# A change to a kernel

A Trainium2 kernel in raw Bass. Each change is traced through the code before it is run; then its result is given, and at the end why.

## The inputs

From the reference program:

~~~python
kernel_name = 'mk_gnn_resnorm_d1_gnn_r8_62d724'
~~~

The reference program's inputs, by name, type and shape:

~~~text
x: float32 [8192, 256]
src: int32 [131072]
dst: int32 [131072]
edge_attr_64: float32 [131072, 64]
L0_gnn_w_e: float32 [64, 256]
L0_gnn_b_e: float32 [256]
L0_gnn_w1: float32 [256, 256]
L0_gnn_b1: float32 [256]
L0_gnn_w2: float32 [256, 256]
L0_gnn_b2: float32 [256]
L0_gnn_bn1_g: float32 [256]
L0_gnn_bn1_b: float32 [256]
L0_gnn_in_w: float32 [768, 256]
L0_gnn_in_b: float32 [768]
L0_gnn_out_w: float32 [256, 256]
L0_gnn_out_b: float32 [256]
L0_gnn_bn2_g: float32 [256]
L0_gnn_bn2_b: float32 [256]
L0_gnn_m_w1: float32 [256, 512]
L0_gnn_m_b1: float32 [512]
L0_gnn_m_w2: float32 [512, 256]
L0_gnn_m_b2: float32 [256]
L0_gnn_bn3_g: float32 [256]
L0_gnn_bn3_b: float32 [256]
~~~

## The kernel

This version passes the check below. Parts that the changes do not touch are left out, as marked.

~~~python
from contextlib import ExitStack
import concourse.bass as bass
from concourse import mybir
fp32 = mybir.dt.float32
f32r = mybir.dt.float32r
i32 = mybir.dt.int32
ALU = mybir.AluOpType
ACT = mybir.ActivationFunctionType
AX = mybir.AxisListType
N, C, E, ED = 8192, 256, 131072, 64
H, NPG = 4, 32
DH = C // H
CC = C // 128
P = 128
TG = 8
GE = TG * P
NG = E // GE
PG = TG // 2
NP = NG * PG
IT = 32
GI = NG // IT
TI = GI * PG // 2
ND = NP // 2
NB = N // IT
NX = 8
NM = 8
NEA = 3
AHEAD = 3
XB = 16
XB_ROWS = N // XB // P
XB_PAIR = XB * PG + 16
SLACK = 1
# ... lines 33 to 38 stand in the diff
NODE_TURNS = 13
LAST = {
    ND - 3: ((IT - 2, 0),),
    ND - 2: ((IT - 2, 1),),
    ND - 1: ((IT - 2, 4),),
    ND: ((IT - 2, 5), (IT - 2, 6), (IT - 2, 7), (IT - 2, 8)),
    ND + 1: ((IT - 2, 14),),
    ND + 2: ((IT - 1, 3), (IT - 1, 0), (IT - 1, 1), (IT - 2, 9), (IT - 1, 4), (IT - 2, 10),
# ... lines 47 to 53 left out
EA_PE = XB_PAIR // PG + 1
# ... lines 55 to 64 left out
def gnn_layer(nc, t, out):
    k = Kept()
    k.t, k.out = t, out
    k.sum_dram = nc.dram_tensor("sum_dram", (N, C), fp32, kind="Internal").ap()
    k.oT_dram = nc.dram_tensor("oT_dram", (IT, P, CC, NB), fp32, kind="Internal").ap()
    k.xb_dram = nc.dram_tensor("xb_dram", (N, C), fp32, kind="Internal").ap()
    with ExitStack() as ctx:
        def sb(name, shape, dt=fp32):
            return ctx.enter_context(nc.sbuf_tensor(name, shape, dt))
        k.bank = [ctx.enter_context(nc.psum_tensor(f"bank{n}", [P, 512], fp32)) for n in range(6)]
        k.EA, k.G = k.bank[0:4], k.bank[4]
# ... lines 76 to 89 stand in the diff
        k.be_rows, k.be_hl = sb("be_rows", [P, C]), sb("be_hl", [P, C], f32r)
        k.be_ones = sb("be_ones", [P, P], f32r)
        k.xrow = sb("xrow", [P, 2, XB_ROWS, C])
        k.iwT, k.owT = sb("iwT", [P, CC, 3 * C]), sb("owT", [P, CC, C])
        k.w1, k.w2 = sb("w1", [P, CC, C]), sb("w2", [P, CC, C])
# ... lines 95 to 102 stand in the diff
        k.vn = sb("vn", [P, 2, C])
        k.dif, k.probT = sb("dif", [P, 2 * H, NPG]), sb("probT", [P, 2 * H, P])
        k.ex = k.prob = k.dif
        k.mx, k.sm, k.rs = sb("mx", [P, 2 * H]), sb("sm", [P, 2 * H]), sb("rs", [P, 2 * H])
        k.oT = sb("oT", [P, NOT, CC, NB])
        k.h1, k.z = sb("h1", [P, CC, NB]), sb("z", [P, CC, NB])
        k.o = k.h1
        k.h2 = sb("h2", [P, 4, NB])
        k.xn = sb("xn", [P, 2, 2, C])
        k.y = k.xn
        k.dst_g = k.h2[:, :, :].rearrange("p c n -> p (c n)").bitcast(i32)
        k.dst_p = k.oT[:, 0:2, :, :].rearrange("p a c (g t) -> p (a c g) t", t=TG).bitcast(i32)
        k.gammas = k.xn[:, :, :, :].rearrange("p a b c -> p (a b) c")[:, 0:3, :]
        k.r = k.y[:, 0, :, :]
        k.stats, k.mv = sb("stats", [P, 2, 6]), sb("mv", [P, 2, 2])
        k.logv, k.root = sb("logv", [P, 2]), sb("root", [P, 2])
        k.rstd, k.fix = sb("rstd", [P, 2]), sb("fix", [P, 2])
        program(nc, k)
# ... lines 121 to 127 stand in the diff
        s_src, s_src2, s_dstg, s_dstp = (sem(f"s_{n}_loaded") for n in (
            "src", "src_rest", "dst_groups", "dst_tiles"))
        s_we, s_vec, s_in, s_ow, s_w1, s_w2, s_m1, s_m2, s_gam = (
            sem(f"s_{n}_loaded") for n in ("we", "vectors", "in_w", "out_w", "w1", "w2",
                                           "m1", "m2", "gammas"))
        s_ber = sem("s_be_rows_loaded")
        s_xrow = [sem(f"s_x_part_{n}") for n in range(2)]
        s_xadd, s_xbst = sem("s_be_added"), [sem(f"s_xb_stored_{n}") for n in range(2)]
        s_ident, s_set, s_own = sem("s_ident"), sem("s_banks_set"), sem("s_setup_chain")
        s_base, s_baseT = sem("s_base_made"), sem("s_base_spread")
        s_scaled, s_fold, s_c0, s_mc = (sem(n) for n in ("s_weights_scaled", "s_v_bias_folded",
                                                         "s_c0_made", "s_m1_c0"))
        s_bias, s_spread = sem("s_biases_made"), sem("s_base_copied")
# ... lines 141 to 151 stand in the diff
        s_sc, s_dif, s_exp, s_prob, s_soft = (sem(n) for n in (
            "s_scores", "s_scores_shifted", "s_exp", "s_probs", "s_softmax_chain"))
        s_av, s_oc = sem("s_attention_out"), sem("s_attention_out_copied")
        s_ost = [sem(f"s_oT_stored_{n}") for n in range(NOT)]
        s_p1, s_h1, s_p2, s_o, s_z = (sem(n) for n in ("s_w1_product", "s_h1", "s_w2_product",
                                                       "s_out_made", "s_z"))
        s_p3, s_h2, s_p4 = sem("s_m1_product"), sem("s_h2"), sem("s_m2_product")
        s_xn = [sem(f"s_x_rows_{n}") for n in range(2)]
        s_r, s_st, s_mv, s_log, s_root, s_rs, s_y = (sem(n) for n in (
            "s_row", "s_stats", "s_variance", "s_log_variance", "s_root", "s_rstd_chain", "s_y"))
        s_out = [sem(f"s_out_stored_{n}") for n in range(2)]
        s_go = sem("s_general_go")
        g = General(sem)
# ... lines 165 to 168 left out
        def _(sp):
            def load_ea(n):
                if n >= NEA:
                    sp.wait_ge(s_prod, 2 * (n - NEA) + 2)
                sp.dma_start(ea[:, n % NEA, :], t["ea"][n, :, :]).then_inc(s_ea[n % NEA], 16)
# ... lines 174 to 179 left out
            def preload(i):
                if i >= 2:
                    sp.wait_ge(s_pre[i % 2], 16 * (i // 2))
                sp.dma_start(aggT[:, :, i * NB:(i + 1) * NB],
                             t["xT"][i, :, :, :]).then_inc(s_pre[i % 2], 16)
            sp.dma_start(k.srcs[:, 0:8 * TG], t["srcs"][:, 0:8 * TG]).then_inc(s_src, 16)
            sp.dma_start(k.dst_g[:, :], t["dst_g"]).then_inc(s_dstg, 16)
            load_ea(0)
            sp.dma_start(k.dst_p[:, :, :], t["dst_p"]).then_inc(s_dstp, 16)
            sp.dma_start(k.srcs[:, 8 * TG:], t["srcs"][:, 8 * TG:]).then_inc(s_src2, 16)
            load_ea(1)
            load_xT(0)
            for i in range(AHEAD):
# ... lines 193 to 201 left out
            for turn in range(TURNS):
                i, p = turn // TI, turn % TI
                if turn % 2 == 1 and turn // 2 + 2 < NG:
# ... lines 205 to 212 left out
                if p == 3 and i + AHEAD < IT:
                    preload(i + AHEAD)
# ... lines 215 to 240 left out
            with sp.If(sp.value_load(k.bad_i[0:1, 0:1], min_val=0, max_val=1) > 0):
                stored()
                sp.sem_inc(s_go, 1)
                general_sync(nc, k, g, sp)
            stored()
        @block.gpsimd
        def _(pool):
            nc.gpsimd.memset(ident[:, :], 0.0).then_inc(s_ident, 1)
            pool.wait_ge(s_ident, 1)
# ... lines 250 to 256 stand in the diff
            for q in range(NP):
                if q == 0:
                    pool.wait_ge(s_src, 16)
                if q == 8 * PG:
                    pool.wait_ge(s_src2, 16)
                if q == XB_PAIR:
                    for n in range(2):
                        pool.wait_ge(s_xbst[n], 16 * (XB // 2))
                if NX <= q < XB_PAIR:
                    pool.wait_ge(s_seed, q - NX + 1)
                if q >= XB_PAIR and q % 2 == 0:
                    pool.wait_ge(s_prod, q // 2 - 2)
                for n in range(2):
                    at = 2 * q + n
                    pool.indirect_dma_start(
                        xg[:, q % NX, n * C:(n + 1) * C], None,
                        t["x"] if q < XB_PAIR else k.xb_dram[:, :],
                        bass.IndirectOffsetOnAxis(k.srcs[:, at:at + 1], 0)
                    ).then_inc(s_xg[q % NX], 16)
            with pool.If(pool.value_load(k.bad_i[0:1, 0:1], min_val=0, max_val=1) > 0):
# ... lines 277 to 279 left out
        def _(act):
# ... lines 281 to 286 left out
            act.dma_start(k.owT[:, :, :], t["out_w"]).then_inc(s_ow, 16)
            act.dma_start(k.w1[:, :, :], t["w1"]).then_inc(s_w1, 16)
            act.dma_start(k.w2[:, :, :], t["w2"]).then_inc(s_w2, 16)
            act.dma_start(k.m1[:, :, :], t["m1"]).then_inc(s_m1, 16)
            act.dma_start(k.m2[:, :, :], t["m2"]).then_inc(s_m2, 16)
            def seed(q):
                act.wait_ge(s_xg[q % NX], 32 * (q // NX + 1))
# ... lines 294 to 305 stand in the diff
            def biased(to, of, bias, func):
                for c in range(CC):
                    ins = nc.scalar.activation(to[:, c, :], of[:, c * NB:(c + 1) * NB], func,
                                               bias=bias[:, c:c + 1])
                return ins
            def attention(i, step):
                if step == 4:
                    if i == 0:
                        act.wait_ge(s_vec, 16)
                    biased(k.kT, X[0], vecT[:, V_INB + 2:V_INB + 4], ACT.Identity)
                    biased(k.qT, X[2], vecT[:, V_INB:V_INB + 2], ACT.Identity).then_inc(s_qc, 1)
                if step == 6:
                    act.wait_ge(s_dif, i + 1)
                    nc.scalar.activation(k.ex[:, :, :], k.dif[:, :, :], ACT.Exp,
                                         scale=DH ** -0.5).then_inc(s_exp, 1)
                if step == 9:
                    if i == IT - 1:
                        act.wait_ge(s_v, i + 1)
                    nc.scalar.copy(k.vn[:, :, :].rearrange("p b c -> p (b c)"),
                                   X[1 if i < 2 else 0][:, :]
                                   ).then_inc(s_vc, 1)
                if step == 11:
# ... lines 328 to 331 left out
                    nc.scalar.copy(k.oT[:, i % NOT, :, :].rearrange("p c n -> p (c n)"), X[1][:, :]
                                   ).then_inc(s_oc, 1)
            def node(j, step):
                A, B, L, M, D = (X[1], X[1], X[1], X[2], X[2]) if j < IT - 1 else (
                    EA[0], EA[1], EA[2], EA[0], EA[1])
                if step == 1:
                    if j >= IT - 2:
                        act.wait_ge(s_p1, j + 1)
                    biased(k.h1, A, vecT[:, V_B1:V_B1 + 2], ACT.Relu).then_inc(s_h1, 1)
# ... lines 341 to 350 left out
                if step in (7, 8):
                    half = step - 7
                    if j >= IT - 3:
                        act.wait_ge(s_p3, 2 * j + half + 1)
                    biased(k.h2[:, 2 * half:2 * half + 2, :], (L, M)[half],
                           k.mb1[:, 2 * half:2 * half + 2], ACT.Relu).then_inc(s_h2, 1)
# ... lines 357 to 364 left out
                                         ).then_inc(s_root, 1)
            seed(0)
            seed(1)
            for turn in range(TURNS):
                a, b = 2 * turn, 2 * turn + 1
                for q in (a + 2, b + 2):
                    if q < NP:
# ... lines 372 to 378 stand in the diff
                if turn % 2 == 0 and EA_PE <= n < NG:
                    act.wait_ge(s_ea[n % NEA], 16 * (n // NEA + 1))
                for i, step in heads_in(turn):
                    attention(i, step)
                for j, step in nodes_in(turn):
                    node(j, step)
            with act.If(act.value_load(k.bad_i[0:1, 0:1], min_val=0, max_val=1) > 0):
                act.wait_ge(s_go, 1)
                general_scalar(nc, k, g, act)
        @block.vector
        def _(dve):
            made = [0]
            def step_of(ins):
                ins.then_inc(s_own, 1)
# ... lines 393 to 401 stand in the diff
            dve.wait_ge(s_ber, 16)
            step_of(nc.vector.tensor_scalar(k.be_hl[:, :], k.be_rows[:, :], 0.0, None, ALU.mult))
            settle()
            for row in (0, 32):
                nc.vector.tensor_scalar(k.be_ones[row:row + 1, :], ident[row:row + 1, :], 0.0, 1.0,
                                        ALU.mult, ALU.add)
            step_of(nc.vector.tensor_copy(k.be_hl[0:1, :], k.be_rows[0:1, :]))
            settle()
# ... lines 410 to 441 stand in the diff
                    dve.wait_ge(s_ow, 16)
                    dve.wait_ge(s_w2, 16)
                    dve.wait_ge(s_m2, 16)
                    for n, (w, blocks) in enumerate(((k.w2, CC), (k.owT, CC), (k.m2, 4))):
                        ins = nc.vector.scalar_tensor_tensor(
                            w[:, :, :], w[:, :, :], BN_SCALE,
                            k.gammas[:, n:n + 1, :].to_broadcast([P, blocks, C]),
# ... lines 449 to 451 left out
                    for n, v in enumerate((V_G1, V_G2, V_G3)):
                        ins = nc.vector.tensor_scalar(s12[:, 2 * n:2 * n + 2], vecT[:, v:v + 2],
                                                      BN_SCALE, None, ALU.mult)
                    step_of(ins)
                if turn == FOLD_TURN:
                    settle()
                    nc.vector.tensor_tensor(s12[:, 6:8], s12[:, 0:2], s12[:, 2:4], ALU.add)
# ... lines 459 to 462 left out
                    step_of(nc.vector.tensor_tensor(k.c3[:, :], vecT[:, V_A1:V_A1 + 2],
                                                    vecT[:, V_A2:V_A2 + 2], ALU.add))
                    settle()
                    step_of(nc.vector.tensor_tensor(k.c0[:, :], k.c0[:, :], k.fold[:, :], ALU.add))
                    settle()
                    step_of(nc.vector.tensor_tensor(k.c0[:, :], k.c0[:, :], k.c3[:, :], ALU.add))
                    settle()
                    dve.wait_ge(s_fold, 1)
                    nc.vector.tensor_tensor(k.c0[:, :], k.c0[:, :], X[1][:, 0:2], ALU.add
                                            ).then_inc(s_c0, 1)
                    dve.wait_ge(s_c0, 1)
                    step_of(nc.vector.tensor_tensor(k.c3[:, :], k.c0[:, :],
                                                    vecT[:, V_MB2:V_MB2 + 2], ALU.add))
                    settle()
                    step_of(nc.vector.tensor_tensor(k.c3[:, :], k.c3[:, :], s12[:, 4:6], ALU.mult))
                    settle()
                    nc.vector.tensor_tensor(k.c3[:, :], k.c3[:, :], vecT[:, V_A3:V_A3 + 2],
                                            ALU.add)
                if turn == BIAS_TURN:
# ... lines 482 to 492 stand in the diff
                nc.vector.tensor_tensor(
                    part, k.be_rows[:, :].unsqueeze(1).to_broadcast([P, XB_ROWS, C]), part, ALU.add).then_inc(s_xadd, 1)
# ... lines 495 to 507 stand in the diff
                        dve.wait_ge(s_pre[m], 16)
# ... lines 509 to 518 stand in the diff
                if step == 5:
                    dve.wait_ge(s_sc, i + 1)
                    for g in quarter:
                        ins = nc.vector.tensor_reduce(k.mx[g, :], scores[g, :, g], AX.X, ALU.max)
                    ins.then_inc(s_soft, 1)
                    dve.wait_ge(s_soft, 4 * i + 1)
                    for g in quarter:
                        ins = nc.vector.tensor_tensor(
                            k.dif[g, :, :], scores[g, :, g],
# ... lines 528 to 535 stand in the diff
                    nc.vector.reciprocal(k.rs[:, :], k.sm[:, :]).then_inc(s_soft, 1)
                    dve.wait_ge(s_soft, 4 * i + 3)
                    nc.vector.tensor_tensor(k.prob[:, :, :], k.ex[:, :, :],
                                            k.rs[:, :].unsqueeze(2).to_broadcast([P, 2 * H, NPG]),
                                            ALU.mult).then_inc(s_soft, 1)
                    dve.wait_ge(s_soft, 4 * i + 4)
                    for g in quarter:
                        ins = nc.vector.transpose(k.probT[g, :, g], k.prob[g, :, :])
                    ins.then_inc(s_prob, 1)
            def node(j, step):
                B, D = (X[1], X[2]) if j < IT - 1 else (EA[1], None)
                row = k.y[:, j % 2, :, :]
                if step == 4:
# ... lines 549 to 552 left out
                    for c in range(CC):
                        ins = nc.vector.scalar_tensor_tensor(
                            k.o[:, c, :], k.xT[:, j % NXT, c, :], s12[:, 6 + c:7 + c],
                            B[:, c * NB:(c + 1) * NB], ALU.mult, ALU.add)
                    ins.then_inc(s_o, 1)
                if step == 9 and j == IT - 1:
                    dve.wait_ge(s_xn[j % 2], 16 * (j // 2 + 1))
                    for b in range(2):
                        dve.wait_ge(s_p4, IT + b)
                        nc.vector.tensor_tensor(row[:, b, :], EA[1 + 2 * b][:, 0:C], row[:, b, :],
                                                ALU.add).then_inc(s_r, 1)
                        dve.wait_ge(s_r, IT + b)
                        nc.vector.bn_stats(k.stats[:, b, :], row[:, b, :]).then_inc(s_st, 1)
# ... lines 566 to 568 left out
                elif step == 9:
                    dve.wait_ge(s_p4, j + 1)
                    dve.wait_ge(s_xn[j % 2], 16 * (j // 2 + 1))
                    nc.vector.tensor_tensor(row.rearrange("p b c -> p (b c)"), D[:, :],
                                            row.rearrange("p b c -> p (b c)"), ALU.add).then_inc(s_r, 1)
                if step == 10 and j < IT - 1:
                    dve.wait_ge(s_r, j + 1)
                    for b in range(2):
                        ins = nc.vector.bn_stats(k.stats[:, b, :], row[:, b, :])
# ... lines 578 to 582 left out
                if step == 11:
# ... lines 584 to 588 left out
                    nc.vector.scalar_tensor_tensor(k.fix[:, :], var, LN_EPS, k.fix[:, :],
                                                   ALU.add, ALU.mult).then_inc(s_rs, 1)
                    dve.wait_ge(s_rs, 3 * j + 2)
                    nc.vector.scalar_tensor_tensor(k.rstd[:, :], k.fix[:, :], 1.5, k.root[:, :],
                                                   ALU.add, ALU.mult).then_inc(s_rs, 1)
                    dve.wait_ge(s_rs, 3 * j + 3)
                    for b in range(2):
                        ins = nc.vector.tensor_scalar(row[:, b, :], row[:, b, :],
                                                      k.mv[:, b, 0:1], k.rstd[:, b:b + 1],
                                                      ALU.subtract, ALU.mult)
                    ins.then_inc(s_y, 1)
            add_be(0)
# ... lines 601 to 609 stand in the diff
                        add_agg(n - 2)
                    if n < XB:
                        add_be(n)
                    if n < NG:
                        make_onehot(n)
                weights(turn)
                for i, step in heads_in(turn):
                    attention(i, step)
                for j, step in nodes_in(turn):
                    node(j, step)
            with dve.If(dve.value_load(k.bad_i[0:1, 0:1], min_val=0, max_val=1) > 0):
# ... lines 621 to 623 left out
        def _(pe):
            def product(to, blocks, stationary, moving, start=True, stop=True, skip=False):
                for c in range(blocks):
                    ins = nc.tensor.matmul(to, stationary(c), moving(c),
                                           start=start and c == 0, stop=stop and c == blocks - 1,
                                           skip_group_check=skip)
                return ins
            pe.wait_ge(s_ident, 2)
            for b in EA:
                for n in range(4):
                    ins = nc.tensor.matmul(b[:, n * P:(n + 1) * P], ident[:, :], ident[:, :],
# ... lines 635 to 643 stand in the diff
                n, h = d // 2, d % 2
                if h == 0 and n < EA_PE:
                    pe.wait_ge(s_ea[n % NEA], 16 * (n // NEA + 1))
                pe.wait_ge(s_seed, 2 * d + 2)
                if 2 * d < XB_PAIR:
                    for tile in range(4):
                        nc.tensor.matmul(
                            EA[(2 * d + tile // 2) % 4][:, tile % 2 * C:(tile % 2 + 1) * C],
                            k.be_ones[:, :], k.be_hl[:, :], start=False, stop=True,
                            skip_group_check=True)
                for two in range(2):
                    for pair in range(2):
                        rows = slice(pair * ED, (pair + 1) * ED)
                        at = (2 * h + two) * P
                        ins = nc.tensor.matmul(EA[(2 * d + pair) % 4][:, two * C:(two + 1) * C],
                                               ea[rows, n % NEA, at:at + P], k.we[rows, :],
                                               start=False, stop=True,
# ... lines 661 to 678 stand in the diff
                for c in range(CC):
                    ins = nc.tensor.transpose(G[:, c * P:(c + 1) * P],
                                              k.agg[:, c * P:(c + 1) * P], ident[:, :])
                ins.then_inc(s_aggT, 1)
            def weights(turn):
                if turn == FOLD_TURN:
                    pe.wait_ge(s_scaled, 1)
                    pe.wait_ge(s_vec, 16)
                    pe.wait_ge(s_oc, 2)
                    for b in range(CC):
                        ins = product(X[1][:, b:b + 1], CC,
# ... lines 690 to 692 left out
                if turn == BIAS_TURN:
                    pe.wait_ge(s_c0, 1)
                    pe.wait_ge(s_m1, 16)
                    for b in range(4):
                        ins = product(X[1][:, 4 + b:5 + b], CC,
# ... lines 698 to 700 left out
            def attention(i, step):
                xT = k.xT[:, i % NXT, :, :]
                if step in (2, 3):
# ... lines 704 to 707 left out
                    for n, b in ((1, 0),) if step == 2 else ((1, 1), (0, 0), (0, 1)):
                        if i == 0 and step == 2:
                            pe.wait_ge(s_in, 16)
                            pe.wait_ge(s_spread, 1)
# ... lines 712 to 716 left out
                        product((X[2], X[0])[n][:, b * NB:(b + 1) * NB], CC,
                                lambda c: k.iwT[:, c, o:o + P], lambda c: xT[:, c, :])
                if step == 5:
                    pe.wait_ge(s_qc, i + 1)
                    for b in range(2):
                        row = slice(b * P, (b + 1) * P)
                        for h in range(H):
                            at, c = DH * (h % 2), h // 2
                            col = (2 * b + c) * P
                            ins = nc.tensor.matmul(X[2 * (h % 2)][:, col:col + P],
                                                   k.qT[at:at + DH, c, row], k.kT[at:at + DH, c, row],
                                                   start=True, stop=True)
                    ins.then_inc(s_sc, 1)
                if step in (7, 8) and i >= 2:
# ... lines 731 to 733 left out
                    ins = product(X[0][:, b * C:(b + 1) * C], CC,
# ... lines 735 to 738 left out
                if step == 12:
                    if i == 1:
                        pe.wait_ge(s_oc, 1)
                    for b in range(2):
                        ins = product(X[1][:, b * C:(b + 1) * C], CC,
# ... lines 744 to 746 left out
                if step == 10:
# ... lines 748 to 752 left out
                    for b in range(2):
                        for h in range(H):
                            at, col = DH * (h % 2), h // 2 * NB + b * P
                            ins = nc.tensor.matmul(X[1][at:at + DH, col:col + P],
# ... lines 757 to 760 left out
            def node(j, step):
                A, B, L, M, D = (X[1], X[1], X[1], X[2], X[2]) if j < IT - 1 else (
                    EA[0], EA[1], EA[2], EA[0], EA[1])
                if step == 0:
# ... lines 765 to 769 left out
                    pe.wait_ge(s_added, min(GI * (j + 1) + SLACK, NG))
                    for b in range(CC):
                        ins = product(A[:, b * NB:(b + 1) * NB], CC,
                                      lambda c: k.w1[:, c, b * P:(b + 1) * P],
                                      lambda c: aggT[:, c, j * NB:(j + 1) * NB])
                    ins.then_inc(s_p1, 1)
                def from_attention(b, start=True):
                    product(B[:, b * NB:(b + 1) * NB], CC,
# ... lines 778 to 780 left out
                def from_edges(b):
                    return product(B[:, b * NB:(b + 1) * NB], CC,
                                   lambda c: k.w2[:, c, b * P:(b + 1) * P],
                                   lambda c: k.h1[:, c, :], start=False, skip=j == IT - 1)
                def second_layer(b):
                    row = slice(b * P, (b + 1) * P)
                    to = D[:, b * C:(b + 1) * C]
                    product(to, 4, lambda c: k.h2[:, c, row], lambda c: k.m2[:, c, :], stop=False)
                    for c in range(CC):
                        ins = nc.tensor.matmul(to[:, c * P:(c + 1) * P], k.z[:, c, row],
                                               ident[:, :], start=False, stop=c == CC - 1)
# ... lines 792 to 806 left out
                if step in (6, 7):
                    half = step - 6
                    if half == 0:
                        pe.wait_ge(s_o, j + 1)
                    if j >= IT - 2 and half == 1:
                        pe.wait_ge(s_r, IT - 2)
                    for b in range(2):
                        col = (2 * half + b) * P
                        ins = product((L, M)[half][:, b * NB:(b + 1) * NB], CC,
                                      lambda c: k.m1[:, c, col:col + P], lambda c: k.o[:, c, :])
                    ins.then_inc(s_p3, 1)
                if step == 9 and j == IT - 1:
                    half = EA[1], EA[3]
                    pe.wait_ge(s_z, IT)
                    for b in range(2):
                        for c in range(CC):
                            nc.tensor.matmul(half[b][:, c * P:(c + 1) * P],
                                             k.z[:, c, b * P:(b + 1) * P], ident[:, :],
                                             start=c == 0, stop=False, skip_group_check=True)
                    for two in range(2):
                        pe.wait_ge(s_h2, 2 * IT - 1 + two)
                        for b in range(2):
                            for c in (2 * two, 2 * two + 1):
                                ins = nc.tensor.matmul(half[b][:, 0:C],
# ... lines 831 to 833 left out
                            if two == 1:
# ... lines 835 to 842 left out
            for turn in range(TURNS):
                if turn < ND:
                    products(turn)
                if turn % 2 == 1 and 3 <= turn <= 2 * NG + 1:
                    sum_group(turn // 2 - 1)
                if turn % 2 == 0 and 4 <= turn < 2 * NG + 4:
# ... lines 849 to 854 left out
            with pe.If(pe.value_load(k.bad_i[0:1, 0:1], min_val=0, max_val=1) > 0):
                pe.wait_ge(s_go, 1)
                general_tensor(nc, k, g, pe)
class General:
    TILES, BLOCKS = E // P, N // P
    def __init__(self, sem):
        self.init, self.load, self.x, self.rows, self.store = (sem(n) for n in (
            "s_init", "s_tile_loaded", "s_x_rows_g", "s_sum_rows", "s_rows_stored"))
        self.below, self.we, self.dst, self.T, self.featT, self.prod = (sem(n) for n in (
            "s_below", "s_we_g", "s_dst_cast", "s_tile_transposed", "s_featT", "s_product"))
        self.msg, self.sum, self.new, self.chain, self.free = (sem(n) for n in (
            "s_msg", "s_summed", "s_rows_new", "s_general_chain", "s_tile_free"))
        self.turn, self.block, self.blockT, self.placed, self.wl = (sem(n) for n in (
            "s_general_turn", "s_block_loaded", "s_block_transposed", "s_block_placed",
            "s_we_rows"))
        self.nl, self.p1, self.h1, self.p2, self.o, self.z = (sem(n) for n in (
            "s_g_loaded", "s_g_w1", "s_g_h1", "s_g_w2", "s_g_out", "s_g_z"))
        self.p3, self.h2, self.p4, self.norm, self.y, self.out = (sem(n) for n in (
            "s_g_m1", "s_g_h2", "s_g_m2", "s_g_norm", "s_g_y", "s_g_stored"))
        self.log, self.root = sem("s_g_log"), sem("s_g_root")
    @staticmethod
    def buffers(k):
        b = Kept()
        rows = k.xg
        b.rows_x, b.rows_s, b.msg = rows[:, 0, 0:C], rows[:, 0, C:2 * C], rows[:, 1, 0:C]
# ... lines 880 to 883 left out
        b.src_i, b.dst_i, b.to_i = (k.dst_g[:, n:n + 1] for n in range(3))
        return b
def general_sync(nc, k, g, sp):
# ... lines 887 to 894 left out
    with sp.Fori(0, g.TILES) as n:
        sp.wait_ge(g.free, n + 1)
        for to, of in ((b.src_i, t["src"]), (b.dst_i, t["dst"])):
            sp.dma_start(to, of[bass.ds(n * P, P)].rearrange("(p a) -> p a", a=1)
                         ).then_inc(g.load, 16)
        sp.dma_start(b.feat, t["edge_attr"][bass.ds(n * P, P), :]).then_inc(g.load, 16)
    sp.wait_ge(g.store, 16 * g.TILES)
    with sp.Fori(0, g.BLOCKS) as n:
        sp.wait_ge(g.placed, n + 1)
        sp.dma_start(b.block_rows, k.sum_dram[bass.ds(n * P, P), :]).then_inc(g.block, 16)
    x_blocks = t["x"].rearrange("(i b p) c -> i p b c", b=2, p=P)
    out_blocks = k.out.rearrange("(i b p) c -> i p b c", b=2, p=P)
    with sp.Fori(0, IT) as j:
        sp.wait_ge(g.out, 16 * j + 16)
        sp.dma_start(k.xT[:, 0, :, :], t["xT"][bass.ds(j, 1), :, :, :].rearrange(
            "a p c n -> (a p) c n")).then_inc(g.nl, 16)
        sp.dma_start(k.oT[:, 0, :, :], k.oT_dram[bass.ds(j, 1), :, :, :].rearrange(
            "a p c n -> (a p) c n")).then_inc(g.nl, 16)
        sp.dma_start(k.xn[:, 0, :, :], x_blocks[bass.ds(j, 1), :, :, :].rearrange(
            "a p b c -> (a p) b c")).then_inc(g.nl, 16)
        sp.wait_ge(g.y, j + 1)
        sp.dma_start(out_blocks[bass.ds(j, 1), :, :, :].rearrange("a p b c -> (a p) b c"),
                     k.y[:, 0, :, :]).then_inc(g.out, 16)
    sp.wait_ge(g.out, 16 * IT + 16)
def general_pool(nc, k, g, pool):
# ... lines 920 to 922 left out
    nc.gpsimd.affine_select(out=b.below, in_=b.below, compare_op=ALU.is_gt, fill=0.0, base=0,
                            pattern=[[-1, P]], channel_multiplier=1).then_inc(g.below, 1)
    pool.wait_ge(g.init, 64)
    pool.sem_inc(g.free, 1)
    with pool.Fori(0, g.TILES) as n:
        pool.wait_ge(g.load, 48 * n + 48)
        pool.sem_inc(g.turn, 1)
        pool.indirect_dma_start(b.rows_x, None, t["x"],
                                bass.IndirectOffsetOnAxis(b.src_i, 0)).then_inc(g.x, 16)
        pool.indirect_dma_start(b.rows_s, None, k.sum_dram[:, :],
                                bass.IndirectOffsetOnAxis(b.dst_i, 0)).then_inc(g.rows, 16)
        pool.wait_ge(g.new, n + 1)
        pool.sem_inc(g.turn, 1)
        pool.indirect_dma_start(k.sum_dram[:, :], bass.IndirectOffsetOnAxis(b.to_i, 0),
                                b.rows_s, None, bounds_check=N - 1,
# ... lines 938 to 940 left out
def general_scalar(nc, k, g, act):
    b, X = General.buffers(k), k.X
# ... lines 943 to 945 left out
    with act.Fori(0, IT) as j:
        act.wait_ge(g.p1, j + 1)
        for c in range(CC):
            ins = nc.scalar.activation(k.h1[:, c, :], X[2][:, c * NB:(c + 1) * NB], ACT.Relu,
# ... lines 950 to 957 left out
        for c in range(4):
            ins = nc.scalar.activation(k.h2[:, c, :], X[c // 2][:, c % 2 * NB:(c % 2 + 1) * NB],
                                       ACT.Relu, bias=k.mb1[:, c:c + 1])
# ... lines 961 to 966 left out
def general_vector(nc, k, g, dve):
    b, X, bank = General.buffers(k), k.X, k.bank
    nc.vector.memset(b.we[ED:P, :], 0.0).then_inc(g.wl, 1)
    nc.vector.tensor_copy(b.featT[ED:P, :], k.ident[ED:P, ED:ED + 1].to_broadcast([P - ED, P])
                          ).then_inc(g.wl, 1)
    dve.wait_ge(g.below, 2)
    with dve.Fori(0, g.TILES) as n:
# ... lines 974 to 983 left out
        nc.vector.tensor_reduce(b.earlier, b.same_low, AX.X, ALU.max).then_inc(g.chain, 1)
        dve.wait_ge(g.chain, 4 * n + 3)
        nc.vector.scalar_tensor_tensor(b.to_f, b.earlier, float(N), b.dst_f, ALU.mult, ALU.add
# ... lines 987 to 991 left out
        nc.vector.tensor_tensor(b.msg, bank[2][:, 0:C], b.rows_x, ALU.add).then_inc(g.msg, 1)
        dve.wait_ge(g.msg, 2 * n + 1)
        nc.vector.tensor_scalar(b.msg, b.msg, 0.0, None, ALU.max).then_inc(g.msg, 1)
        dve.wait_ge(g.sum, n + 1)
        dve.wait_ge(g.rows, 16 * n + 16)
        nc.vector.tensor_tensor(b.rows_s, bank[3][:, 0:C], b.rows_s, ALU.add).then_inc(g.new, 1)
    dve.sem_inc(g.placed, 1)
    with dve.Fori(0, g.BLOCKS) as n:
        dve.wait_ge(g.blockT, n + 1)
        nc.vector.tensor_copy(k.aggT[:, :, bass.ds(n * P, P)],
# ... lines 1002 to 1004 left out
    with dve.Fori(0, IT) as j:
        dve.wait_ge(g.p2, j + 1)
        dve.sem_inc(g.turn, 1)
        for c in range(CC):
            ins = nc.vector.scalar_tensor_tensor(k.o[:, c, :], k.xT[:, 0, c, :],
                                                 k.s12[:, 6 + c:7 + c],
                                                 X[1][:, c * NB:(c + 1) * NB], ALU.mult, ALU.add)
        ins.then_inc(g.o, 1)
        dve.wait_ge(g.p4, j + 1)
        nc.vector.tensor_tensor(k.r[:, :, :].rearrange("p b c -> p (b c)"), X[2][:, :],
                                k.xn[:, 0, :, :].rearrange("p b c -> p (b c)"), ALU.add
# ... lines 1016 to 1031 left out
        nc.vector.scalar_tensor_tensor(k.fix[:, :], var, LN_EPS, k.fix[:, :], ALU.add, ALU.mult
                                       ).then_inc(g.norm, 1)
        dve.wait_ge(g.norm, 6 * j + 5)
        nc.vector.scalar_tensor_tensor(k.rstd[:, :], k.fix[:, :], 1.5, k.root[:, :], ALU.add,
                                       ALU.mult).then_inc(g.norm, 1)
        dve.wait_ge(g.norm, 6 * j + 6)
        for n in range(2):
            ins = nc.vector.tensor_scalar(k.y[:, 0, n, :], k.r[:, n, :], k.mv[:, n, 0:1],
                                          k.rstd[:, n:n + 1], ALU.subtract, ALU.mult)
        ins.then_inc(g.y, 1)
def general_tensor(nc, k, g, pe):
    b, X, bank, ident = General.buffers(k), k.X, k.bank, k.ident
    pe.wait_ge(g.we, 32)
    pe.wait_ge(g.wl, 2)
    with pe.Fori(0, g.TILES) as n:
        pe.wait_ge(g.dst, n + 1)
        nc.tensor.transpose(bank[1][:, 0:P], b.dst_f.to_broadcast([P, P]), ident[:, :])
        nc.tensor.transpose(bank[0][0:ED, 0:P], b.feat, ident[:, :]).then_inc(g.T, 1)
# ... lines 1050 to 1052 left out
        pe.wait_ge(g.msg, 2 * n + 2)
        nc.tensor.matmul(bank[3][:, 0:C], b.same, b.msg, start=True, stop=True).then_inc(g.sum, 1)
    with pe.Fori(0, g.BLOCKS) as n:
        pe.wait_ge(g.block, 16 * n + 16)
        pe.wait_ge(g.placed, n + 1)
        for c in range(CC):
            ins = nc.tensor.transpose(bank[0][:, c * P:(c + 1) * P],
                                      b.block_rows[:, c * P:(c + 1) * P], ident[:, :])
# ... lines 1061 to 1067 left out
    with pe.Fori(0, IT) as j:
        pe.wait_ge(g.nl, 48 * j + 48)
        pe.sem_inc(g.turn, 1)
        for n in range(CC):
            ins = product(X[2][:, n * NB:(n + 1) * NB], CC,
                          lambda c: k.w1[:, c, n * P:(n + 1) * P],
                          lambda c: k.aggT[:, c, bass.ds(j * NB, NB)])
# ... lines 1075 to 1077 left out
        for n in range(CC):
            to = X[1][:, n * NB:(n + 1) * NB]
# ... lines 1080 to 1086 left out
        for n in range(4):
            ins = product(X[n // 2][:, n % 2 * NB:(n % 2 + 1) * NB], CC,
# ... lines 1089 to 1093 left out
        for n in range(2):
            row = slice(n * P, (n + 1) * P)
            to = X[2][:, n * C:(n + 1) * C]
            product(to, 4, lambda c: k.h2[:, c, row], lambda c: k.m2[:, c, :], stop=False)
            for c in range(CC):
                ins = nc.tensor.matmul(to[:, c * P:(c + 1) * P], k.z[:, c, row], ident[:, :],
                                       start=False, stop=c == CC - 1)
        ins.then_inc(g.p4, 1)
def kernel(**inputs):
# ... lines 1103 to 1110 left out
    x, src, dst, ea = (np.asarray(inputs[n]) for n in ("x", "src", "dst", "edge_attr_64"))
    vectors = ("in_b", "b1", "b2", "bn1_g", "bn1_b", "out_b", "bn2_g", "bn2_b", "m_b1", "m_b2",
               "bn3_g", "bn3_b")
    laid = {
        "x": x, "src": src, "dst": dst, "edge_attr": ea,
        "xT": x.reshape(IT, NB, CC, P).transpose(0, 3, 2, 1),
        "srcs": src.reshape(NG * TG, P).T,
        "dst_g": dst.reshape(NG, GE),
        "dst_p": dst.reshape(NG, TG, P).transpose(2, 0, 1),
        "ea": ea.reshape(NG, 2, 2, 2, P, ED).transpose(0, 2, 5, 1, 3, 4).reshape(NG, P, 4 * P),
# ... lines 1121 to 1135 left out
    out = nc.dram_tensor("out_0_dram", (N, C), fp32, kind="ExternalOutput").ap()
# ... lines 1137 to 1139 left out
~~~

## The check

Each version is built for the chip and then run in the instruction-level simulator with its race detector on. The run must end, and the outputs must be finite and agree with the reference within bounds. A version can fail by a data race, a semaphore race, a deadlock, NaN or inf, wrong values, a read of memory that it has not written, or a refusal by the build. The simulator fills memory that was never written with NaN and refuses most reads of bytes that still belong to an earlier tile. The race detector takes semaphore waits and drains, with what follows from them, as order. Queue order serves between TensorE's matmuls and transposes, except in the row-tile case below; on another engine it does not order a compute instruction's write after an earlier compute instruction's read, whatever the distance. It also counts as data races, when nothing orders them, two engines on one PSUM bank and 32-partition quadrant, reads included; two matmuls from different row tiles of one tiling mode into one bank and quadrant; and two Pool instructions in which different Q7 cores both read or both write the same 16 partitions, the cores being counted from each operand's start partition. A wait on an engine's compute instruction covers its earlier compute instructions. Most reads of SBUF or PSUM bytes last written under another tensor's name are refused, padding included.

## Change 1, to the kernel above

~~~diff
--- before.py
+++ after.py
@@ -33,6 +33,9 @@
 BN_SCALE = 1.0 / (1.0 + 1e-5) ** 0.5
 LN_EPS = 1e-5
 PER = N // NG
+SUB = 2
+TS = TG // SUB
+W = P // SUB
 V_INB, V_B1, V_B2, V_G1, V_A1, V_OB, V_G2, V_A2, V_MB1, V_MB2, V_G3, V_A3 = (
     0, 6, 8, 10, 12, 14, 16, 18, 20, 24, 26, 28)
 NV = 30
@@ -76,14 +79,15 @@
         k.both = ctx.enter_context(nc.psum_tensor("both", [P, 1024], fp32))
         k.X = [k.both[:, 0:512], k.bank[5], k.both[:, 512:1024]]
         k.aggT = sb("aggT", [P, CC, N])
-        k.ident, k.iota = sb("ident", [P, P]), sb("iota", [P, P])
+        k.ident, k.iota = sb("ident", [P, P]), sb("iota", [P, W])
         k.even, k.eps = sb("even", [P, 1]), sb("eps", [P, 1])
         k.vecT = sb("vecT", [P, NV])
         k.s12 = sb("s12", [P, 8])
         k.c0, k.c3, k.mb1 = sb("c0", [P, CC]), sb("c3", [P, CC]), sb("mb1", [P, 4])
         k.fold = sb("fold", [P, CC])
-        k.base_i, k.bad_i = sb("base_i", [P, P], i32), sb("bad_i", [P, 1], i32)
-        k.lohi = sb("lohi", [P, 6])
+        k.base_i, k.bad_i = sb("base_i", [P, SUB, P], i32), sb("bad_i", [P, 1], i32)
+        k.lohi = sb("lohi", [P, 6, SUB])
+        k.bad = sb("bad", [P, 1])
         k.srcs = sb("srcs", [P, NG * TG], i32)
         k.rel = sb("rel", [P, NG, TG])
         k.we = sb("we", [P, C])
@@ -95,8 +99,8 @@
         k.m1, k.m2 = sb("m1", [P, CC, 2 * C]), sb("m2", [P, 4, C])
         k.xg = sb("xg", [P, NX, 2 * C])
         k.ea = sb("ea", [P, NEA, 4 * P])
-        k.mh, k.ml = sb("mh", [P, NM, 2 * C], f32r), sb("ml", [P, NM, 2 * C], f32r)
-        k.onehot = sb("onehot", [P, 2, TG, P], f32r)
+        k.msg = sb("msg", [P, NM, 2 * C])
+        k.onehot = sb("onehot", [P, 2, TG, W])
         k.agg = sb("agg", [P, C])
         k.xT = sb("xT", [P, NXT, CC, NB])
         k.qT, k.kT = sb("qT", [P, CC, NB]), sb("kT", [P, CC, NB])
@@ -121,7 +125,7 @@
 def program(nc, k):
     t, EA, G, X = k.t, k.EA, k.G, k.X
     aggT, ident, vecT, s12 = k.aggT, k.ident, k.vecT, k.s12
-    xg, ea, mh, ml, onehot = k.xg, k.ea, k.mh, k.ml, k.onehot
+    xg, ea, msg, onehot = k.xg, k.ea, k.msg, k.onehot
     with ExitStack() as ctx:
         def sem(name):
             return ctx.enter_context(nc.semaphore(name))
@@ -141,11 +145,10 @@
         s_ea = [sem(f"s_edge_attr_{n}") for n in range(NEA)]
         s_xg = [sem(f"s_gathered_{n}") for n in range(NX)]
         s_be = sem("s_be_split")
-        s_seed, s_prod, s_mh, s_ml = (sem(n) for n in ("s_x_seeded", "s_ea_product", "s_msg_high",
-                                                       "s_msg_low"))
+        s_seed, s_prod, s_msg = (sem(n) for n in ("s_x_seeded", "s_ea_product", "s_msg_made"))
         s_seg, s_agg, s_aggT, s_added = (sem(n) for n in (
             "s_group_summed", "s_agg_copied", "s_agg_transposed", "s_agg_added"))
-        s_oh = sem("s_onehot_made")
+        s_oh, s_half = sem("s_onehot_made"), sem("s_first_half_added")
         s_pre = [sem(f"s_agg_preloaded_{n}") for n in range(2)]
         s_xT = [sem(f"s_xT_loaded_{n}") for n in range(NXT)]
         s_qc, s_v, s_vc = sem("s_q_k_copied"), sem("s_v"), sem("s_v_copied")
@@ -250,7 +253,7 @@
             nc.gpsimd.affine_select(out=ident[:, :], in_=ident[:, :], compare_op=ALU.not_equal,
                                     fill=1.0, base=0, pattern=[[-1, P]],
                                     channel_multiplier=1).then_inc(s_ident, 1)
-            nc.gpsimd.iota(k.iota[:, :], [[1, P]], base=0, channel_multiplier=0,
+            nc.gpsimd.iota(k.iota[:, :], [[1, W]], base=0, channel_multiplier=0,
                            allow_small_or_imprecise_dtypes=True).then_inc(s_ident, 1)
             nc.gpsimd.iota(k.even[:, :], [[1, 1]], base=0, channel_multiplier=PER,
                            allow_small_or_imprecise_dtypes=True).then_inc(s_ident, 1)
@@ -294,12 +297,12 @@
                 if q < 4:
                     act.wait_ge(s_set, 1)
                 else:
-                    act.wait_ge(s_ml, q - 3)
+                    act.wait_ge(s_msg, q - 3)
                 nc.scalar.copy(EA[q % 4][:, :], xg[:, q % NX, :]).then_inc(s_seed, 1)
-            def high(q):
+            def message(q):
                 act.wait_ge(s_prod, q // 2 + 1)
-                nc.scalar.activation(mh[:, q % NM, :], EA[q % 4][:, :], ACT.Relu
-                                     ).then_inc(s_mh, 1)
+                nc.scalar.activation(msg[:, q % NM, :], EA[q % 4][:, :], ACT.Relu
+                                     ).then_inc(s_msg, 1)
             def copy_agg(n):
                 act.wait_ge(s_seg, n + 1)
                 nc.scalar.copy(k.agg[:, :], G[:, 0:C]).then_inc(s_agg, 1)
@@ -372,7 +375,7 @@
                         seed(q)
                 for q in (a, b):
                     if q < NP:
-                        high(q)
+                        message(q)
                 if turn % 2 == 1 and 3 <= turn <= 2 * NG + 1:
                     copy_agg(turn // 2 - 1)
                 n = turn // 2 + 1
@@ -393,9 +396,9 @@
                 made[0] += 1
             def settle():
                 dve.wait_ge(s_own, made[0])
-            lo, hi, base, bad, span, off = (k.lohi[:, n:n + 1] for n in range(6))
+            lo, hi, base, bad, span, off = (k.lohi[:, n, :] for n in range(6))
+            even = k.even[:, 0:1].to_broadcast([P, SUB])
             dve.wait_ge(s_ident, 4)
-            step_of(nc.vector.tensor_copy(G[:, 2 * P:3 * P], k.iota[:, :]))
             nc.vector.tensor_scalar(k.be_ones[:, :], ident[:, :], 0.0, None, ALU.mult)
             nc.vector.memset(k.eps[:, :], LN_EPS)
             step_of(nc.vector.memset(k.probT[:, :, :], 0.0))
@@ -410,32 +413,40 @@
             nc.vector.tensor_tensor(k.be_hl[32:33, :], k.be_rows[0:1, :],
                                     k.be_hl[0:1, :].bitcast(fp32), ALU.subtract).then_inc(s_be, 1)
             dve.wait_ge(s_dstg, 16)
-            nc.vector.tensor_reduce(hi, k.dst_g[:, :], AX.X, ALU.max)
-            step_of(nc.vector.tensor_reduce(lo, k.dst_g[:, :], AX.X, ALU.min))
+            by_sub = k.dst_g[:, :].rearrange("p (s e) -> p s e", s=SUB)
+            nc.vector.tensor_reduce(hi, by_sub, AX.X, ALU.max)
+            step_of(nc.vector.tensor_reduce(lo, by_sub, AX.X, ALU.min))
             settle()
-            step_of(nc.vector.tensor_scalar(base, lo, float(N - P), None, ALU.min))
+            step_of(nc.vector.tensor_scalar(base, lo, float(N - W), None, ALU.min))
             settle()
             nc.vector.tensor_tensor(span, hi, base, ALU.subtract)
-            nc.vector.tensor_tensor(bad, lo, k.even[:, :], ALU.subtract)
-            step_of(nc.vector.tensor_tensor(off, base, k.even[:, :], ALU.subtract))
+            nc.vector.tensor_tensor(bad, lo, even, ALU.subtract)
+            step_of(nc.vector.tensor_tensor(off, base, even, ALU.subtract))
             settle()
-            nc.vector.tensor_scalar(span, span, float(P - 1), None, ALU.is_gt)
+            nc.vector.tensor_scalar(span, span, float(W - 1), None, ALU.is_gt)
             nc.vector.tensor_scalar(bad, bad, float(-PER * SLACK), None, ALU.is_lt)
-            step_of(nc.vector.tensor_scalar(off, off, float(AHEAD * NB - (GI - 1) * PER - P), None,
+            step_of(nc.vector.tensor_scalar(off, off, float(AHEAD * NB - (GI - 1) * PER - W), None,
                                             ALU.is_gt))
             settle()
-            step_of(nc.vector.tensor_tensor(bad, bad, span, ALU.max))
+            step_of(nc.vector.tensor_reduce(
+                k.bad[:, :], k.lohi[:, 3:6, :].rearrange("p a s -> p (a s)"), AX.X, ALU.max))
             settle()
-            nc.vector.tensor_tensor(bad, bad, off, ALU.max).then_inc(s_base, 1)
+            nc.vector.tensor_copy(lo, k.bad[:, 0:1].to_broadcast([P, SUB])).then_inc(s_base, 1)
             dve.wait_ge(s_baseT, 1)
             dve.wait_ge(s_dstp, 16)
-            step_of(nc.vector.tensor_tensor(
-                k.rel[:, :, :], k.dst_p[:, :, :],
-                X[0][:, 0:P].unsqueeze(2).to_broadcast([P, NG, TG]), ALU.subtract))
-            nc.vector.tensor_copy(k.base_i[:, :], X[0][:, 0:P])
-            step_of(nc.vector.tensor_reduce(span, X[0][:, P:2 * P], AX.X, ALU.max))
+            for sub in range(SUB):
+                tiles = slice(sub * TS, (sub + 1) * TS)
+                ins = nc.vector.tensor_tensor(
+                    k.rel[:, :, tiles], k.dst_p[:, :, tiles],
+                    X[0][:, sub * P:(sub + 1) * P].unsqueeze(2).to_broadcast([P, NG, TS]),
+                    ALU.subtract)
+            step_of(ins)
+            nc.vector.tensor_copy(k.base_i[:, :, :].rearrange("p s n -> p (s n)"),
+                                  X[0][:, 0:SUB * P])
+            step_of(nc.vector.tensor_reduce(k.bad[:, :], X[0][:, SUB * P:(SUB + 1) * P], AX.X,
+                                            ALU.max))
             settle()
-            nc.vector.tensor_copy(k.bad_i[:, :], span).then_inc(s_spread, 1)
+            nc.vector.tensor_copy(k.bad_i[:, :], k.bad[:, :]).then_inc(s_spread, 1)
             def weights(turn):
                 if turn == SCALE_TURN:
                     dve.wait_ge(s_gam, 16)
@@ -482,11 +493,6 @@
                     dve.wait_ge(s_mc, 1)
                     nc.vector.tensor_tensor(k.mb1[:, :], X[1][:, 4:8], vecT[:, V_MB1:V_MB1 + 4],
                                             ALU.add).then_inc(s_bias, 1)
-            def low(q):
-                dve.wait_ge(s_mh, q + 1)
-                nc.vector.scalar_tensor_tensor(ml[:, q % NM, :], EA[q % 4][:, :], 0.0,
-                                               mh[:, q % NM, :].bitcast(fp32), ALU.max,
-                                               ALU.subtract).then_inc(s_ml, 1)
             def add_be(n):
                 dve.wait_ge(s_xrow[n % 2], 16 * (n // 2 + 1))
                 part = k.xrow[:, n % 2, :, :]
@@ -495,13 +501,14 @@
             def make_onehot(n):
                 nc.vector.tensor_tensor(
                     onehot[:, n % 2, :, :],
-                    G[:, 2 * P:3 * P].unsqueeze(1).to_broadcast([P, TG, P]),
-                    k.rel[:, n, :].unsqueeze(2).to_broadcast([P, TG, P]),
+                    k.iota[:, :].unsqueeze(1).to_broadcast([P, TG, W]),
+                    k.rel[:, n, :].unsqueeze(2).to_broadcast([P, TG, W]),
                     ALU.is_equal).then_inc(s_oh, 1)
             def add_agg(n):
-                at = nc.vector.value_load(k.base_i[0:1, n:n + 1], min_val=0, max_val=N - P)
+                at = [nc.vector.value_load(k.base_i[0:1, sub, n:n + 1], min_val=0, max_val=N - W)
+                      for sub in range(SUB)]
                 dve.wait_ge(s_aggT, n + 1)
-                if n == NG - 1:
+                if n:
                     dve.wait_ge(s_added, n)
                 if n == 0:
                     for m in range(AHEAD - 1):
@@ -509,10 +516,13 @@
                 block = n // GI + AHEAD - 1
                 if n % GI == 0 and block < IT:
                     dve.wait_ge(s_pre[block % 2], 16 * (block // 2 + 1))
-                window = aggT[:, :, bass.ds(at, P)]
-                nc.vector.tensor_tensor(window,
-                                        G[:, 0:C].rearrange("p (c n) -> p c n", n=P),
-                                        window, ALU.add).then_inc(s_added, 1)
+                sums = G[:, 0:C].rearrange("p (c n) -> p c n", n=P)
+                for sub in range(SUB):
+                    if sub:
+                        dve.wait_ge(s_half, n + 1)
+                    window = aggT[:, :, bass.ds(at[sub], W)]
+                    nc.vector.tensor_tensor(window, sums[:, :, sub * W:(sub + 1) * W], window,
+                                            ALU.add).then_inc(s_added if sub else s_half, 1)
             def attention(i, step):
                 quarter = [slice(n * NPG, (n + 1) * NPG) for n in range(P // NPG)]
                 scores = k.both[:, :].rearrange("p (h n) -> p h n", n=P)
@@ -528,8 +538,7 @@
                             k.mx[g, :].unsqueeze(2).to_broadcast([NPG, 2 * H, NPG]), ALU.subtract)
                     ins.then_inc(s_dif, 1)
                 if step == 7:
-                    if i == IT - 1:
-                        dve.wait_ge(s_exp, i + 1)
+                    dve.wait_ge(s_exp, i + 1)
                     nc.vector.tensor_reduce(k.sm[:, :], k.ex[:, :, :], AX.X, ALU.add
                                             ).then_inc(s_soft, 1)
                     dve.wait_ge(s_soft, 4 * i + 2)
@@ -601,9 +610,6 @@
             make_onehot(0)
             for turn in range(TURNS):
                 a, b = 2 * turn, 2 * turn + 1
-                for q in (a, b):
-                    if q < NP:
-                        low(q)
                 n = turn // 2
                 if turn % 2 == 0 and n >= 1:
                     if 2 <= n < NG + 2:
@@ -635,9 +641,10 @@
                                            start=n == 0, stop=n == 3, skip_group_check=True)
             ins.then_inc(s_set, 1)
             pe.wait_ge(s_base, 1)
-            nc.tensor.transpose(X[0][:, 0:P], k.lohi[:, 2:3].to_broadcast([P, P]), ident[:, :])
-            nc.tensor.transpose(X[0][:, P:2 * P], k.lohi[:, 3:4].to_broadcast([P, P]), ident[:, :]
-                                ).then_inc(s_baseT, 1)
+            for n, row in enumerate((k.lohi[:, 2, 0:1], k.lohi[:, 2, 1:2], k.lohi[:, 0, 0:1])):
+                ins = nc.tensor.transpose(X[0][:, n * P:(n + 1) * P], row.to_broadcast([P, P]),
+                                          ident[:, :])
+            ins.then_inc(s_baseT, 1)
             pe.wait_ge(s_be, 1)
             pe.wait_ge(s_we, 16)
             def products(d):
@@ -661,18 +668,18 @@
                                                skip_group_check=True)
                 ins.then_inc(s_prod, 1)
             def sum_group(n):
-                if n == NG - 1:
-                    pe.wait_ge(s_ml, NP)
+                pe.wait_ge(s_oh, n + 1)
+                pe.wait_ge(s_msg, PG * (n + 1))
+                if n >= 1:
                     pe.wait_ge(s_added, n)
-                else:
-                    pe.wait_ge(s_oh, n + 2)
-                for tile in range(TG):
-                    q, two = PG * n + tile // 2, tile % 2
-                    for half in (mh, ml):
-                        ins = nc.tensor.matmul(G[:, 0:C], onehot[:, n % 2, tile, :],
-                                               half[:, q % NM, two * C:(two + 1) * C],
-                                               start=tile == 0 and half is mh,
-                                               stop=tile == TG - 1 and half is ml)
+                for tile in range(TS):
+                    for sub in range(SUB):
+                        at = sub * TS + tile
+                        q, two = PG * n + at // 2, at % 2
+                        ins = nc.tensor.matmul(G[sub * W:(sub + 1) * W, 0:C],
+                                               onehot[:, n % 2, at, :],
+                                               msg[:, q % NM, two * C:(two + 1) * C],
+                                               start=tile == 0, stop=tile == TS - 1)
                 ins.then_inc(s_seg, 1)
             def transpose_agg(n):
                 pe.wait_ge(s_agg, n + 1)
~~~

### Trace

1. The hunks in order.
 - Constants SUB=2, TS=4, W=64.
 - iota becomes [P,64]. base_i becomes [P,2,P], lohi becomes [P,6,2], and k.bad [P,1] is new.
 - mh/ml (f32r) become one fp32 `msg`. onehot becomes [P,2,8,64] fp32.
 - s_mh/s_ml become s_msg, and s_half is new.
 - Pool iota is narrower. ACT `seed` waits s_msg and `high` becomes `message`.
 - The DVE copy of iota into G is gone. The base/bad set-up works per half group.
 - `low` is removed. make_onehot reads SBUF iota. add_agg makes two adds.
 - Attention step 7 always waits s_exp.
 - PE makes three transposes into X[0], and sum_group writes G[0:64] and G[64:128].

2. Shapes. dst_g is [128,1024], so `by_sub` is [P,2,512] and reduces to [P,2]. Rows 3, 4, 5 of lohi are bad, span, off, and `k.lohi[:, 3:6, :]` flattens to 6 columns. X[0] takes 3*128=384 of 512 columns, within one bank. base_i takes X[0][:,0:256]. SBUF use shrinks: two 16 KiB message buffers become one, and onehot goes from 8 KiB to 4 KiB.

3. Set-up hazards. Is `lo` overwritten while still being read? Its readers (`base`, `bad`) are followed by `settle()`. `k.bad` is written by the reduce and settled before its copy to `lo`. It is rewritten only after s_baseT, which PE raises after s_base. All three transposes read rows written at or before the s_base instruction. k.rel is written by two ops; the `step_of(ins)` and the last `settle()` precede make_onehot(0). `k.iota` is the third s_ident increment at the latest, and DVE waits for 4. Dropping one step_of drops one count from `made` too.

4. Windows. PER=64. Half a group is 512 edges, about 32 nodes at 16 edges per node, so a 64-wide window fits sorted random destinations. The off limit is 768-192-64=512, so group 4b+3 reaches at most 256b+192+512+64=256(b+3), exactly the preloaded edge. base is at most 8128, and 8128+64=8192. The low guard keeps lo ≥ even-64 per half, which the SLACK of one group at node step 0 covers. Tiles 0..3 pair with half 0 in both dst_g and dst_p.

5. sum_group. For n=0: tile 0 half 0 goes to G[0:64] with start, then at=4 goes to G[64:128] with start. Do the second start's bits wipe the first group? The Trainium skill's PSUM page gives the zero region as bank × written quadrants; quadrants 0-1 and 2-3 are disjoint. All matmuls have K=128, so they are not different row tiles. Output start 64 with 64 columns is a legal column tile. Both operands are fp32. Slots: at=4 gives q=4n+2 and at=7 gives q=4n+3, two=1, which is right.

6. G reuse. sum_group(n) at turn 2n+3 waits `s_added, n`, so add_agg(n-1) has read G. That add_agg is at DVE turn 2n+2 and needs s_aggT n from PE turn 2n+2, so there is no cycle. s_msg 4n+4 comes at ACT turn 2n+1. For n=127: turn 257, s_msg 512, s_added 127. The ACT read of G ends with s_agg before the transposes. DVE no longer reads an iota from G, so that bank conflict source is gone.

7. Message slots. message(q) overwrites q-8. At ACT turn T it waits s_prod T+1, which covers PE turns up to T-1. The reader sum_group((q-8)//4) is at turn T-1 (T even) or T-2 (T odd): closed. seed(4) waits s_msg 1, raised at turn 0, so EA[0] has been read.

8. onehot slots. make_onehot(n) overwrites n-2. add_agg(n-2) sits just before it and waits s_aggT n-1, later on PE than sum_group(n-2).

9. add_agg. The windows of the two halves may overlap. The second waits `s_half, n + 1`; the first waits s_added n for n≥1. s_added still rises once per group, so node step 0 keeps its meaning. The value_load bytes were settled during set-up.

10. Waits lost with `low`. DVE used to learn at each turn T that ACT had made the message of T, hence everything of T-1. Now it learns this only on even turns, through s_aggT, and one turn less. Attention step 7 reads ex from ACT step 6: now explicit. Step 5 has s_sc, step 9 has s_p4 and s_xn, step 10 has s_r. Node step 4's waits (lines 549 to 552) and the first ones of step 11 are left out; their sufficiency cannot be checked.

11. Does PE lose knowledge of DVE? Formerly s_oh n+2 at turn 2n+3 covered DVE turns up to 2n+1. Now s_added n from turn 2n+2 covers the same. Even turns had up to T-3 both ways. If attention step s falls on turn 8i+s, PE step 7 overwriting X[0] scores read at DVE step 5 is still covered. Turns 3 and 4 know less, and they need little beyond s_spread, which is waited explicitly.

12. Does ACT lose knowledge of DVE? Formerly seed's s_ml wait gave DVE turns up to T-2. On odd turns copy_agg's s_seg gives the same. On even turns it is now T-3 plus the next add_agg. The printed ACT reads of DVE data carry s_dif. The z and root lines are left out.

13. Last node on EA. EA's only reader beside it is now `message`, and sum_group(127) waits s_msg 512 before PE reaches later work, replacing s_ml NP. Closed.

14. Remaining risk: hidden lines of General.buffers naming a removed or reshaped buffer, and hidden conditional waits in DVE node steps 4 and 11. The printed lines hold no fault. The riskiest new access is the overlapping second-half add, closed by `dve.wait_ge(s_half, n + 1)`. The forecast is a pass; failing that, a data race from an implied order lost with `low`.

Verdict before the run: it passes the check (chance of passing: 75 in 100).

### Result

The version passed the check.

## Why change 1 passed

A near version failed with a data race:

~~~text
RaceCondition: Single-core race (core 0)
READ(dif) without proper synchronization with prior op WRITE(dif) which is Activation instruction #34, but this READ is only synchronized with Activation instructions through #33.
Prior Instruction I-4296 : ACT Activation wait:S[s_scores_shifted]>=1 out=[dt.float32@dif_set:[[256, 128], [1, 256]]] in=[dt.float32@dif_set:[[256, 128], [1, 256]], 0, 0.125, 0] func=ActivationFunctionType.Exp  update:S[s_exp]++1
Current Instruction I-8026 : DVE TensorReduce out=[dt.float32@sm_set:[[8, 128], [1, 8]]] in=[dt.float32@dif_set:[[256, 128], [32, 8], [1, 32]]] op=AluOpType.add axis=AxisListType.X  update:S[s_softmax_chain]++1
~~~

From that version to this one:

~~~diff
--- before.py
+++ after.py
@@ -539,6 +539,5 @@
                     ins.then_inc(s_dif, 1)
                 if step == 7:
-                    if i == IT - 1:
-                        dve.wait_ge(s_exp, i + 1)
+                    dve.wait_ge(s_exp, i + 1)
                     nc.vector.tensor_reduce(k.sm[:, :], k.ex[:, :, :], AX.X, ALU.add
                                             ).then_inc(s_soft, 1)
~~~

The change removes `low`, and with it `dve.wait_ge(s_mh, q + 1)` for two pairs on every product turn. In the kernel before the change, that wait told DVE that ACT had made the current turn's messages, so everything ACT issued a turn earlier was done, its Exp included. This is why step 7 needed no `dve.wait_ge(s_exp, i + 1)` for `i < IT - 1`.

What remains is weaker. `s_aggT` follows `copy_agg` of the previous ACT turn, which stands before that turn's `attention` calls.

The near version has `low` removed but keeps the condition. Its message names the result: the DVE TensorReduce into `sm` reads `dif`. The Exp that wrote it is Activation instruction #34, while the read is synchronized only through #33. The Exp does update `s_exp`, but nothing made DVE wait for it. `k.ex` and `k.dif` are one buffer, so reader and writer share the bytes.

The passing version waits on `s_exp` for every `i`. The rule comes from the message, and the architecture page agrees: engines run in parallel and synchronize only through semaphores.

The new half-window adds hold by `dve.wait_ge(s_half, n + 1)` and `dve.wait_ge(s_added, n)`. A version without those waits was not run.

On a chip. No chip run of this version is shown, and a pass in the simulator leaves that open.

The trace in hindsight. The forecast was right. Step 10 decided it: it lists the orders lost with `low` and finds the `k.ex` read "now explicit".

The same step overstates one thing: "only on even turns, through `s_aggT`". The first `add_agg` comes at turn 4, so turns 0 and 2 give nothing, and `s_exp` in attention step 7 and `s_sc` in step 5 also carry ACT's progress.

Steps 10, 12 and 14 left doubts on unprinted lines (DVE node steps 4 and 11, ACT's z and root lines, `General.buffers`). The pass settles the first two for the checker, and for `General.buffers` only that the build accepts it; whether the test's input enters that path is not shown. Step 11 assumed turn 8i+s, which is not printed in full.

Step 12 is wrong in two places. It says that the printed ACT reads of DVE data carry `s_dif`, but node steps 7 and 8 also read `k.mb1`, which DVE writes with an update of `s_bias`; no ACT wait on `s_bias` is printed. It also says that `s_seg` gives the same order on odd turns, but at turn 3 `sum_group(0)` waits for no `s_added`, and its `s_oh` wait reaches only `make_onehot(0)`, before DVE's turn loop.

To carry over. When a per-turn stage is removed from one engine, list what its cross-engine wait also ordered, and check that each later read of the other engine's output, especially one whose own wait is conditional, still has a wait that covers its writer.
